# A change to a kernel

A Trainium2 kernel in raw Bass. Each change is traced through the code before it is run; then its result is given, and at the end why.

## The inputs

From the reference program:

~~~python
kernel_name = 'mk_gnn_ffn_d2_gnn_r32_72ac20'
~~~

The reference program's inputs, by name, type and shape:

~~~text
x: float32 [3125, 256]
src: int32 [50000]
dst: int32 [50000]
edge_type_8: int32 [50000]
L0_gnn_basis: float32 [4, 256, 256]
L0_gnn_w_comp: float32 [8, 4]
L0_gnn_bias: float32 [256]
L0_ffn_router_w: float32 [8, 256]
L0_ffn_w1: float32 [8, 682, 256]
L0_ffn_w2: float32 [8, 256, 682]
L0_ffn_w3: float32 [8, 682, 256]
L1_gnn_W_root: float32 [256, 256]
L1_gnn_W_neigh: float32 [256, 256]
L1_gnn_b: float32 [256]
L1_ffn_router_w: float32 [8, 256]
L1_ffn_w1: float32 [8, 256, 256]
L1_ffn_b1: float32 [8, 256]
L1_ffn_w2: float32 [8, 256, 256]
L1_ffn_b2: float32 [8, 256]
~~~

## The kernel

This version passes the check below. Parts that the changes do not touch are left out, as marked.

~~~python
from contextlib import ExitStack
import concourse.bass as bass
from concourse import mybir
F32 = mybir.dt.float32
F16 = mybir.dt.float16
I32 = mybir.dt.int32
ALU = mybir.AluOpType
ACT = mybir.ActivationFunctionType
AX_X = mybir.AxisListType.X
P = 128
N, D = 3125, 256
T = -(-N // P)
NP = T * P
E = 50000
C = 392
NREL, NBASES = 8, 4
KS = 416
X, TOPK = 8, 2
H0 = 682
HH = H0 // 2
HC = 114
NHC = -(-H0 // HC)
CM = TOPK * T
KM = 56
EPS = 1e-5
SKIP = 1.0e6
PACK = 32768
SB = 14
C_SCAT = (224, C)
PB = 4
HALF_BITS = 11
COUNT_1, COUNT_2 = 3, 12
PERM_FROM = 17
GB = 8
# ... lines 35 to 51 stand in the diff
        def sem(name):
            return ctx.enter_context(nc.semaphore(name))
        x = sb("x", [P, T, D])
        hn = sb("hn", [P, T, D])
# ... lines 56 to 66 stand in the diff
        rw = sb("rw", [P, 2, 2, X])
        wc = sb("wc", [P, NBASES])
        gidx = sb("gidx", [P, KS], I32)
        lists = sb("lists", [P, 2 * KS], I32)
        packed, gloc_i = lists[:, 0:KS], lists[:, KS:2 * KS]
        lg = lists[:, 0:4 * T * X].bitcast(F32).rearrange("p (i t e) -> p i t e", i=4, t=T)
        gloc = sb("gloc", [P, KS])
# ... lines 74 to 76 left out
        place = sb("place", [P, 2, C], I32)
        load = sb("load", [P, 2, C], I32)
        block_of = sb("block_of", [1, 2, KS // BPW], I32)
        expert_of = sb("expert_of", [1, KM], I32)
        stg_place = sb("stg_place", [P, 2, SB], I32)
        stg_load = sb("stg_load", [P, 2, SB], I32)
        stg_g = sb("stg_g", [P, 2, GB], I32)
        stats = sb("stats", [P, T, 6])
        mean = sb("mean", [P, T])
        rstd = sb("rstd", [P, T])
        upto = sb("upto", [P, T + 1])
        cnt = sb("cnt", [P, 4, T])
        cnt_i = sb("cnt_i", [P, T], I32)
        hT = sb("hT", [P, 2, 2, P])
        gates = sb("gates", [P, TOPK, T])
# ... lines 92 to 98 stand in the diff
        def at(off, *shape, dt=F32, parts=P):
            n = 1
            for d in shape:
                n *= d
            n = n // 2 if dt == F16 else n
            assert off + n <= ARENA
            v = arena[0:parts, off:off + n]
            if dt != F32:
                v = v.bitcast(dt)
            names = "abc"[:len(shape)]
            if len(shape) > 1:
                v = v.rearrange(f"p ({' '.join(names)}) -> p {' '.join(names)}", **dict(zip(names[:-1], shape)))
            return v
        hot_sort, scan_sort = at(0, T, C, dt=F16), at(T * C, T, C)
        hot_flat, scan_flat = at(0, T * C, dt=F16), at(T * C, T * C)
        basis_sb = [at(k * T * C, NREL, NBASES, D) for k in range(2)]
        w_rel = at(2 * T * C, 2, NREL, D)
        o = 2 * T * C + 2 * NREL * D
        rel_out = at(o, 2, NREL * D)
        raw = at(o, 3, C, dt=I32)
# ... lines 119 to 125 stand in the diff
        count_h = at(o, KS + P, dt=F16)
        count_cols, count_rows = count_h[:, 0:KS], count_h[:, KS:KS + P]
        o += (KS + P) // 2
        CP = C - C_SCAT[0]
        row_of, col_of, part_a, part_b = (at(o + i * CP, CP) for i in range(4))
        part_i = at(o + 4 * CP, CP, dt=I32)
        w13 = at(0, 4, X * H0)
# ... lines 133 to 138 left out
        xs = hnf[:, 0:XB * D].rearrange("p (j d) -> p j d", j=XB)
        o = XB * D
        xsT = hnf[:, o:o + 512].rearrange("p (j k d) -> p j k d", j=2, k=2)
        ys = hnf[:, o + 512:o + 1024].rearrange("p (j d) -> p j d", j=2)
        hid = hnf[:, o + 1024:o + 1024 + H0]
        o += 1024 + H0
        hidT = hnf[:, o:o + 2 * NHC * P].rearrange("p (j k d) -> p j k d", j=2, k=NHC)
        o += 2 * NHC * P
# ... lines 147 to 152 stand in the diff
        acch = at(o, T, 2 * D)
        o += T * 2 * D
        g1 = at(T * (2 * D + 1), 2 * GB, D + 1)
        gath.append([g1[:, b, :] for b in range(2 * GB)])
        hot.append(at(T * (2 * D + 1) + 2 * GB * (D + 1), 2 * GB, P))
        gath.append([at(o + b * 2 * D, 2 * D) for b in range(GB)] +
# ... lines 159 to 161 left out
        w_root, w_neigh, bias1 = at(o, 2, D), at(o + 2 * D, 2, D), at(o + 4 * D, D, parts=1)
        e1w1, e1w2 = at(CM * D, 2, X * D), at(CM * D + 2 * X * D, 2, X * D)
        e1b = at(CM * D + 4 * X * D, 2, X * D, parts=1)
        acc = [acc0[:, :, :], accx, acch]
        width = [D, D + 1, 2 * D]
        ps = ctx.enter_context(nc.psum_tensor("ps", [P, 8, 512], F32))
# ... lines 168 to 175 stand in the diff
        word_out, words_in, perm_out, permuted = map(sem, "word_out words_in perm_out permuted".split())
        scattered = [sem("scattered0"), sem("scattered1")]
        stat_out = sem("stat_out")
        var_out, std_out, normed, turned, turned_in, routed = map(
            sem, "var_out std_out normed turned turned_in routed".split())
        w_rel_out, rel_mm, rel_copied = map(sem, "w_rel_out rel_mm rel_copied".split())
        rel_stored = [sem("rel_stored0"), sem("rel_stored1")]
        gathered = [[sem(f"gathered{l}_{b}") for b in range(2 * GB)] for l in range(3)]
        hot_out = [sem(f"hot_out{l}") for l in range(3)]
        summed = [sem(f"summed{l}") for l in range(3)]
        added = [sem(f"added{l}") for l in range(3)]
# ... lines 187 to 200 stand in the diff
            if isinstance(value, int):
                if value > 0:
                    eng.wait_ge(semaphore, value)
            else:
                eng.wait_ge(semaphore, value)
                eng.sem_inc(passed[e], 1)
        def pairs(eng, body):
            for t in range(3):
                body(t, t % 2)
            with eng.Fori(1, T // 2) as i:
                body(i * 2 + 1, 1)
                body(i * 2 + 2, 0)
        def rounds(eng, n, body):
            body(0)
            with eng.Fori(1, n) as i:
                body(i)
        block = ctx.enter_context(nc.Block())
        @block.sync
        def _(sp):
            full = (T - 1) * P
# ... lines 221 to 223 left out
            sp.dma_start(small[:, :], a["c_small"]).then_inc(consts_in, 16)
            sp.dma_start(starts[:, :], a["c_starts"]).then_inc(consts_in, 16)
            sp.dma_start(count_h, a["c_count"]).then_inc(consts_in, 16)
            sp.wait_ge(zero_set, 1)
            sp.dma_start(x[:, 0:T - 1, :], a["x"][0:full, :].rearrange("(t p) d -> p t d", p=P)
                         ).then_inc(x_in, 16)
            sp.dma_start(x[0:N - full, T - 1, :], a["x"][full:N, :]).then_inc(x_in, 16)
# ... lines 231 to 236 left out
            for k in range(2):
                for r in range(NREL):
                    sp.dma_start(basis_sb[k][r::NREL, :, :, :].rearrange("p a b c -> p a (b c)"),
                                 bases[k * P // NREL:(k + 1) * P // NREL]).then_inc(basis_in[k], 16)
            sp.wait_ge(pad_set, 2)
# ... lines 242 to 257 stand in the diff
            def load_list(l):
                for h in range(2):
                    sp.wait_ge(scattered[h], 16 * sum(C_SCAT[0:l + 1]) // 2)
                sp.dma_start(packed, sorted_edges[l][:, :].rearrange("(p k) o -> p (k o)", p=P)
# ... lines 262 to 264 left out
            sp.wait_ge(edges_placed, 2)
            sp.wait_ge(rel_mm, 4 * T)
            for e in range(X):
                sp.wait_ge(added[0], (e + 1) * (KS // 2 // X))
# ... lines 269 to 316 stand in the diff
            sp.wait_ge(out_stored, 32)
# ... lines 318 to 345 stand in the diff
                        hold("pool", pool, staged_g[l], i * 2 + (h + 1))
                        for b in range(GB):
                            pool.indirect_dma_start(
                                gath[l][h * GB + b][:, 0:D], None, table[:, :],
# ... lines 350 to 385 stand in the diff
                act.wait_ge(var_out, n)
                act.activation(rstd[:, :], rstd[:, :], ACT.Sqrt).then_inc(std_out, 1)
            def turn(n, used, per=1, base=0):
                def body(t, j):
                    hold("act", act, turned, t + (n * T + 1))
                    if not isinstance(t, int) or t >= 2:
                        hold("act", act, used, (t - 1) * per + base)
                    act.copy(hT[:, j, :, :].rearrange("p k d -> p (k d)"), ps[:, 6 + j, 0:D]).then_inc(turned_in, 1)
                return body
            def rel_part(t, j):
                turn(0, rel_mm, 4)(t, j)
                hold("act", act, rel_stored[j], (t - j) * 8)
                for g in range(4):
                    hold("act", act, rel_mm, t * 4 + g + 1)
                    act.copy(rel_out[:, j, g * 512:(g + 1) * 512], ps[:, g, :]).then_inc(rel_copied, 1)
            def softmax_exp(n):
                act.wait_ge(lgm_out, n)
                act.activation(lg[:, 1, :, :], lg[:, 1, :, :], ACT.Exp).then_inc(exp_out, 1)
            def experts(l):
                g = l * KM
                def xsT_copy(k, j):
                    hold("act", act, xs_turned, k + (g + 1))
                    hold("act", act, h_mm, k + (g - 1))
                    act.copy(xsT[:, j, :, :].rearrange("p k d -> p (k d)"), ps[:, 5, 0:D]).then_inc(xsT_in, 1)
                def slot(k, j, last=False):
# ... lines 411 to 415 left out
                    else:
                        hold("act", act, hid_turned, k + g)
                        act.activation(hid[:, 0:D], ps[:, 0, 0:D], ACT.Gelu).then_inc(hid_out, 1)
# ... lines 419 to 436 left out
            def root_part(t, j):
                turn(2, root_mm)(t, j)
                hold("act", act, root_mm, t + 1)
                act.copy(root[:, bass.ds(t, 1), :], ps[:, j:j + 1, 0:D]).then_inc(root_out, 1)
            def neigh_part(t, j):
                turn(3, neigh_mm)(t, j)
                hold("act", act, pre_out, t + 1)
                act.activation(root[:, bass.ds(t, 1), :], root[:, bass.ds(t, 1), :], ACT.Relu).then_inc(h_out, 1)
            def stage(l, first=True, rest=True):
# ... lines 446 to 449 left out
                def body(i):
                    for h in range(2):
                        if not isinstance(i, int):
                            hold("act", act, summed[l], i * (2 * GB) + (h - 1) * GB)
                        act.copy(stg_g[:, h, 0:GB], gidx[:, bass.ds((i * 2 + h) * GB, GB)]).then_inc(staged_g[l], 1)
                        if l == 2 and h == 1:
                            squares(i, 0)
                        elif l == 2 and not isinstance(i, int):
                            squares(i - 1, 1)
# ... lines 459 to 487 left out
        def _(pe):
            pe.wait_ge(consts_in, 64)
            pe.wait_ge(set_pool, 1)
# ... lines 491 to 495 left out
            def turned_tiles(n, source, use):
                def turn(t):
                    if t >= 2:
                        pe.wait_ge(turned_in, n * T + t - 1)
                    for k in range(2):
                        last = pe.transpose(ps[:, 6 + t % 2, k * P:(k + 1) * P], source(t, k), ident)
                    last.then_inc(turned, 1)
# ... lines 503 to 510 left out
            def rel_tile(t, j):
                for g in range(4):
                    if t:
                        pe.wait_ge(rel_copied, 4 * (t - 1) + g + 1)
                    for k in range(2):
                        last = pe.matmul(ps[:, g, :], hT[:, j, k, :],
                                         w_rel[:, k, 2 * g:2 * g + 2, :].rearrange("p a b -> p (a b)"),
                                         start=(k == 0), stop=(k == 1))
                    last.then_inc(rel_mm, 1)
# ... lines 520 to 525 left out
            def permute(first, end):
                n = CP // PB // 2
                def body(i):
                    for h in range(2):
                        hold("pe", pe, perm_out, i * 2 + (h + 1))
                        for b in range(h * PB, (h + 1) * PB):
                            for part in range(2):
                                last = pe.matmul(ps[:, 4 + part, 0:KS], perm_row[:, b, part, :], perm_col[:, b, :],
                                                 start=(isinstance(i, int) and i == 0 and b == 0),
                                                 stop=(isinstance(i, int) and i == n - 1 and b == 2 * PB - 1))
                            last.then_inc(permuted, 1)
                for i in range(first, end):
                    body(i)
            def router_tile(l):
                def use(t, j):
                    for k in range(2):
                        last = pe.matmul(ps[:, 4, t * X:(t + 1) * X], hT[:, j, k, :], rw[:, l, k, :],
                                         start=(k == 0), stop=(k == 1))
                    last.then_inc(routed, 1)
                return use
            def root_tile(t, j):
                if t >= 2:
                    pe.wait_ge(root_out, t - 1)
                for k in range(2):
                    pe.matmul(ps[:, j, 0:D], hT[:, j, k, :], w_root[:, k, :], start=(k == 0), stop=False)
                pe.matmul(ps[:, j, 0:D], ones[0:1, :], bias1, start=False, stop=True).then_inc(root_mm, 1)
            def neigh_tile(t, j):
                if t >= 2:
                    pe.wait_ge(pre_out, t - 1)
                for k in range(2):
                    last = pe.matmul(ps[:, 2 + j, 0:D], hT[:, j, k, :], w_neigh[:, k, :], start=(k == 0), stop=(k == 1))
                last.then_inc(neigh_mm, 1)
            def edge_sums(l):
                w = width[l]
                def body(i):
                    for h in range(2):
                        hold("pe", pe, hot_out[l], i * 2 + (h + 1))
                        for b in range(h * GB, (h + 1) * GB):
                            hold("pe", pe, gathered[l][b], (i + 1) * 16)
                            if l == 2:
                                hold("pe", pe, squared, i * (2 * GB) + (b + 1))
                            k = i * (2 * GB) + b
                            if not isinstance(i, int) or k >= 8:
                                hold("pe", pe, added[l], k - 7)
# ... lines 570 to 575 stand in the diff
                    hold("pe", pe, xs_in[j], (k - j + XB + g) * (16 // XB))
                    hold("pe", pe, xsT_in, k + g)
                    for c in range(2):
                        last = pe.transpose(ps[:, 5, c * P:(c + 1) * P], xs[:, j, c * P:(c + 1) * P], ident)
                    last.then_inc(xs_turned, 1)
                def hidden(k, j, e):
                    hold("pe", pe, xsT_in, k + (g + 1))
                    hold("pe", pe, hid_out, k + g)
                    if l == 0:
                        for w in range(2):
                            for b in range(2):
                                for c in range(2):
                                    last = pe.matmul(ps[:, 2 * w + b, 0:HH], xsT[:, j, c, :],
                                                     w13[:, 2 * w + c, bass.ds(e * H0 + b * HH, HH)],
                                                     start=(c == 0), stop=(c == 1))
                    else:
# ... lines 592 to 594 left out
                        last = pe.matmul(ps[:, 0, 0:D], ones[0:1, :], e1b[:, 0, bass.ds(e * D, D)],
                                         start=False, stop=True)
                    last.then_inc(h_mm, 1)
                def results(k, j, e):
# ... lines 599 to 602 left out
                    if l == 0:
                        for c in range(NHC):
                            n = min(HC, H0 - c * HC)
                            last = pe.matmul(ps[:, 4, 0:D], hidT[0:n, j, c, :], w2[c][0:n, bass.ds(e * D, D)],
                                             start=(c == 0), stop=(c == NHC - 1))
                    else:
# ... lines 609 to 611 left out
                        last = pe.matmul(ps[:, 4, 0:D], ones[0:1, :], e1b[:, 1, bass.ds(e * D, D)],
                                         start=False, stop=True)
                    last.then_inc(y_mm, 1)
                def hidden_turn(k):
                    hold("pe", pe, hid_out, k + (g + 1))
                    for c in range(NHC if l == 0 else 2):
                        n = min(HC, H0 - c * HC) if l == 0 else P
                        step = HC if l == 0 else P
                        last = pe.transpose(ps[0:n, 6 + c // 4, (c % 4) * P:(c % 4 + 1) * P],
                                            hid[:, c * step:c * step + n], ident)
                    last.then_inc(hid_turned, 1)
# ... lines 623 to 631 left out
                pe.wait_ge(tokens_placed, l + 1)
                if l == 0:
                    pe.wait_ge(w13_in, 64 * X)
# ... lines 635 to 645 left out
                results(KM - 1, 1, expert(KM - 1))
            pe.wait_ge(w_rel_out, 1)
            pe.wait_ge(normed, T)
            turned_tiles(0, hn_half, rel_tile)
            pe.wait_ge(list_ready, 1)
            edge_sums(0)
            pe.wait_ge(rw_in, 16)
# ... lines 653 to 658 stand in the diff
            turned_tiles(2, hn_half, root_tile)
            pe.wait_ge(root_out, T)
            edge_sums(1)
            pe.wait_ge(mean_out, 1)
            turned_tiles(3, lambda t, k: accx[:, t, k * P:(k + 1) * P], neigh_tile)
            edge_sums(2)
# ... lines 665 to 670 stand in the diff
            steps = [0]
            def then(ins):
                steps[0] += 1
                ins.then_inc(dve_step, 1)
                dve.wait_ge(dve_step, steps[0])
            def also(ins):
                steps[0] += 1
                ins.then_inc(dve_step, 1)
            def over_p(row, n):
                return row.unsqueeze(2).to_broadcast([row.shape[0], row.shape[1], n])
            def over_n(row, n):
                return row.unsqueeze(1).to_broadcast([row.shape[0], n, row.shape[1]])
            def rank_items(buckets, b, c, hots, scans, hots_flat, scans_flat, result):
# ... lines 684 to 688 left out
                dve.tensor_tensor(cnt[:, 0, 0:b], upto[:, 1:b + 1], upto[:, 0:b], ALU.subtract).then_inc(ranked, 1)
# ... lines 690 to 734 left out
            def sort_edges(l):
# ... lines 736 to 740 left out
                if l == 0:
# ... lines 742 to 744 left out
                    then(dve.tensor_scalar(part_i, load[:, 0, rest], HALF_BITS, None, ALU.logical_shift_right))
                    then(dve.tensor_copy(part_a, part_i))
                    then(dve.tensor_scalar(part_i, load[:, 0, rest], (1 << HALF_BITS) - 1, None, ALU.bitwise_and))
                    then(dve.tensor_copy(part_b, part_i))
                then(dve.scalar_tensor_tensor(sort_f[:, 0, :], sort_i[:, 1, :], float(KS), sort_i[:, 0, :],
                                              ALU.mult, ALU.add))
                then(dve.tensor_tensor(place[:, l, :], sort_f[:, 0, :], sort_f[:, 1, :], ALU.add))
# ... lines 752 to 758 stand in the diff
                            hold("dve", dve, permuted, i * (2 * PB) + (h - 1) * PB)
                        for b in range(h * PB, (h + 1) * PB):
                            c = bass.ds(i * (2 * PB) + b, 1)
                            dve.tensor_scalar(perm_col[:, b, :], count_cols, col_of[:, c], None, ALU.is_equal)
                            for part, of in enumerate((part_a, part_b)):
                                last = dve.tensor_scalar(perm_row[:, b, part, :], count_rows, row_of[:, c], of[:, c],
                                                         ALU.is_equal, ALU.mult)
                        last.then_inc(perm_out, 1)
# ... lines 767 to 769 left out
            def relation_weights():
                dve.wait_ge(wc_in, 16 * NREL)
                for k in range(2):
                    dve.wait_ge(basis_in[k], 16 * NREL)
# ... lines 774 to 778 left out
            def layer_norm(n):
                U = 5
                with dve.Fori(0, T // U) as i:
                    for u in range(U):
                        t = i * U + u
                        dve.bn_stats(stats[:, bass.ds(t, 1), :].rearrange("p a b -> p (a b)"),
                                     x[:, bass.ds(t, 1), :].rearrange("p a b -> p (a b)")).then_inc(stat_out, 1)
# ... lines 786 to 792 left out
                dve.tensor_scalar(mean[:, :], mean[:, :], 0.5, None, ALU.mult).then_inc(var_out, 1)
                dve.wait_ge(std_out, n)
                then(dve.reciprocal(rstd[:, :], rstd[:, :]))
                with dve.Fori(0, T // U) as i:
                    for u in range(U):
                        t = bass.ds(i * U + u, 1)
                        dve.tensor_scalar(hn[:, t, :], x[:, t, :], mean[:, t], rstd[:, t],
                                          ALU.subtract, ALU.mult).then_inc(normed, 1)
# ... lines 801 to 814 left out
            def edge_sums(l):
                w, lst = width[l], min(l, 1)
                def one_hot(i, h):
# ... lines 818 to 820 left out
                    dve.tensor_tensor(hot[l][:, h * GB:(h + 1) * GB, :], over_n(lane, GB), over_p(nodes, P),
                                      ALU.is_equal).then_inc(hot_out[l], 1)
                def add(i, h):
                    for b in range(h * GB, (h + 1) * GB):
# ... lines 825 to 832 left out
                        dve.tensor_tensor(to, to, ps[:, b % 8:b % 8 + 1, 0:w], ALU.add).then_inc(added[l], 1)
                def body(i):
                    one_hot(i, 0)
                    if not isinstance(i, int):
                        add(i - 1, 1)
                    one_hot(i, 1)
                    add(i, 0)
# ... lines 840 to 842 left out
                dve.wait_ge(added[l], KS)
            def route(l):
# ... lines 845 to 848 left out
                dve.tensor_tensor(flat[1], flat[0], over_p(tops[:, 0, :], X), ALU.subtract).then_inc(lgm_out, 1)
                dve.wait_ge(exp_out, l + 1)
# ... lines 851 to 866 left out
                then(dve.reciprocal(tops[:, 1, :], tops[:, 1, :]))
                then(dve.tensor_tensor(gates[:, :, :], gates[:, :, :], over_n(tops[:, 1, :], TOPK), ALU.mult))
                then(dve.tensor_tensor(choice[:, :, :], choice[:, :, :], over_n(beyond, TOPK), ALU.add))
                ch = choice[:, :, :].rearrange("p a b -> p (a b)")
# ... lines 871 to 881 stand in the diff
                def slot(k, j, first=False):
                    if l == 0:
                        hold("dve", dve, act_out, k + 1)
                        dve.tensor_tensor(hid.rearrange("p (b h) -> p b h", b=2), hid.rearrange("p (b h) -> p b h", b=2),
                                          ps[:, 2:4, 0:HH], ALU.mult).then_inc(hid_out, 1)
# ... lines 887 to 894 left out
                def result(k, j):
                    hold("dve", dve, y_mm, k + (g + 1))
                    hold("dve", dve, ys_stored[j], (k - j + g) * 8)
                    dve.tensor_copy(ys[:, j, :], ps[:, 4, 0:D]).then_inc(y_out, 1)
                slot(0, 0, first=True)
                slot(1, 1)
                with dve.Fori(1, KM // 2) as i:
                    slot(i * 2, 0)
                    slot(i * 2 + 1, 1)
# ... lines 904 to 920 stand in the diff
            relation_weights()
            sort_edges(0)
            sort_edges(1)
# ... lines 924 to 943 left out
            dve.tensor_tensor(accx[:, :, 0:D], accx[:, :, 0:D], over_p(deg[:, 1, :], D), ALU.mult).then_inc(mean_out, 1)
            dve.wait_ge(root_out, T)
            for t in range(T):
                dve.memset(acch[:, t, :], 0.0).then_inc(zeroed, 1)
                dve.wait_ge(neigh_mm, t + 1)
                dve.tensor_tensor(root[:, t, :], root[:, t, :], ps[:, 2 + t % 2, 0:D], ALU.add).then_inc(pre_out, 1)
# ... lines 950 to 952 left out
            dve.wait_ge(h_out, T)
            dve.wait_ge(h_stored, 16 * T // TG)
# ... lines 955 to 958 left out
            dve.tensor_tensor(g, g, over_p(deg[:, 1, :], D), ALU.mult).then_inc(gg_out, 1)
# ... lines 960 to 963 left out
            dve.wait_ge(normed, 4 * T)
# ... lines 965 to 968 left out
def kernel(**inputs):
# ... lines 970 to 972 left out
    def c(name):
        return np.ascontiguousarray(inputs[name])
    def edges(name, fill):
        v = np.full(P * C, fill, np.int32)
        v[:E] = inputs[name]
        return v.reshape(P, C)
    i = np.arange(P)
# ... lines 980 to 993 stand in the diff
        "rw": np.ascontiguousarray(rw.reshape(2, X, 2, P).transpose(3, 0, 2, 1)),
        "w1": np.ascontiguousarray(c("L0_ffn_w1").transpose(0, 2, 1)),
        "w3": np.ascontiguousarray(c("L0_ffn_w3").transpose(0, 2, 1)),
        "w2": np.ascontiguousarray(c("L0_ffn_w2").transpose(0, 2, 1)),
        "W_root": c("L1_gnn_W_root"), "W_neigh": c("L1_gnn_W_neigh"),
        "e1w1": c("L1_ffn_w1"), "e1b1": c("L1_ffn_b1").reshape(1, X * D),
        "e1w2": c("L1_ffn_w2"), "e1b2": c("L1_ffn_b2").reshape(1, X * D),
# ... lines 1001 to 1008 left out
~~~

## The check

Each version is built for the chip and then run in the instruction-level simulator with its race detector on. The run must end, and the outputs must be finite and agree with the reference within bounds. A version can fail by a data race, a semaphore race, a deadlock, NaN or inf, wrong values, a read of memory that it has not written, or a refusal by the build. The simulator fills memory that was never written with NaN and refuses most reads of bytes that still belong to an earlier tile.

## Change 1, to the kernel above

~~~diff
--- before.py
+++ after.py
@@ -35,17 +35,16 @@
 BPW = 4
 TG = 5
 XB = 4
-BG = 10
+SCAT_EARLY = 2
 assert C * P >= E and all(c % (2 * SB) == 0 and (C - c) % (2 * PB) == 0 for c in C_SCAT) and KS % (2 * GB) == 0 and GB % BPW == 0
 assert KS >= (E + T * (P - 1)) // P and KM >= (N * TOPK + X * (P - 1)) // P and T % 2 and KM % 2 == 0
 assert T ** BPW < 1 << 24 and P * PACK + N * NREL < 1 << 24 and NP * NREL <= PACK
 def program(nc, a, out):
     rel_table = nc.dram_tensor("rel_table", [NP * NREL, D], F32)
-    x_table = nc.dram_tensor("x_table", [NP, D], F32)
+    hn_tables = [nc.dram_tensor(f"hn_table{i}", [NP, D], F32) for i in range(3)]
     h_table = nc.dram_tensor("h_table", [NP, D], F32)
     sorted_edges = [nc.dram_tensor(f"sorted_edges{l}", [P * KS, 1], I32) for l in range(2)]
-    tok_in = nc.dram_tensor("tok_in", [KM * P, D], F32)
-    tok_out = nc.dram_tensor("tok_out", [KM * P, D], F32)
+    results = nc.dram_tensor("results", [CM * P, D], F32)
     with ExitStack() as ctx:
         def sb(name, shape, dt=F32):
             return ctx.enter_context(nc.sbuf_tensor(name, shape, dt))
@@ -56,11 +55,13 @@
         consts = sb("consts", [P, 3 * P])
         ident, below, lane = (consts[:, i * P:(i + 1) * P] for i in range(3))
         ones = sb("ones", [P, P])
-        small = sb("small", [P, T + 2 * X + T])
+        small = sb("small", [P, T + 2 * X + T + CM])
+        choice_id = small[:, 2 * T + 2 * X:]
         iota_t, iota_x, iota_x8 = small[:, 0:T], small[:, T:T + X], small[:, T + X:T + 2 * X]
         beyond = small[:, T + 2 * X:2 * T + 2 * X]
-        starts = sb("starts", [P, KM + BPW])
-        tok_starts, word_starts = starts[0:1, 0:KM], starts[:, KM:]
+        starts = sb("starts", [P, 2 * KM + BPW])
+        tok_starts, word_starts = starts[0:1, 0:KM], starts[:, KM:KM + BPW]
+        slot_no = starts[:, KM + BPW:]
         slot_word = sb("slot_word", [P, 2, BPW])
         slot_word_i = sb("slot_word_i", [P, 2], I32)
         bias0 = sb("bias0", [P, D])
@@ -92,7 +93,11 @@
         tops = sb("tops", [P, 2, T])
         choice = sb("choice", [P, TOPK, T])
         rank = sb("rank", [P, CM])
-        tplace = sb("tplace", [P, 2, CM], I32)
+        place_i = sb("place_i", [P, 2, CM], I32)
+        place_f = sb("place_f", [P, 2, CM])
+        tok_rows = sb("tok_rows", [P, KM + XB, 2], I32)
+        stg_tok = sb("stg_tok", [P, XB, 2], I32)
+        slot_tok = sb("slot_tok", [P, 3, KM])
         deg = sb("deg", [P, 2, T])
         ARENA = 4 * X * H0 + (NHC - 1) * X * D
         arena = sb("arena", [P, ARENA])
@@ -119,7 +124,6 @@
         work_i = at(o + 3 * C, 3, C, dt=I32)
         work_f = at(o + 6 * C, 2, C)
         o += 2 * NREL * D
-        zeros = at(o, 8 * D)
         perm_row = at(o, 2 * PB, 2, P, dt=F16)
         perm_col = at(o + 2 * PB * P, 2 * PB, KS, dt=F16)
         o += 2 * PB * P + PB * KS
@@ -147,6 +151,8 @@
         w2b = hnf[:, o:o + X * D]
         w2 = [w2a[:, k, :] for k in range(NHC - 1)] + [w2b]
         y_back = at(0, CM, D)
+        hot_rows = [at(o, CM, P) for o in (4 * X * H0, 0)]
+        hot_cols = [at(o + CM * P, CM, KM) for o in (4 * X * H0, 0)]
         root = at(0, T, D)
         accx = at(T * D, T, D + 1)
         o = T * (2 * D + 1)
@@ -168,8 +174,8 @@
         edges_in, consts_in, x_in, wc_in, bias_in, rw_in = map(
             sem, "edges_in consts_in x_in wc_in bias_in rw_in".split())
         basis_in = [sem("basis_in0"), sem("basis_in1")]
-        set_pool, pad_set, zero_set, lists_init, tok_init = map(
-            sem, "set_pool pad_set zero_set lists_init tok_init".split())
+        set_pool, pad_set, zero_set, lists_init = map(
+            sem, "set_pool pad_set zero_set lists_init".split())
         dve_step, ranked, counted, edges_placed, tokens_placed = map(
             sem, "dve_step ranked counted edges_placed tokens_placed".split())
         staged, list_in, list_ready = map(sem, "staged list_in list_ready".split())
@@ -187,14 +193,16 @@
         staged_g = [sem(f"staged_g{l}") for l in range(3)]
         squared, zeroed = sem("squared"), sem("zeroed")
         w13_in, w2_in, e1_in, wl_in = map(sem, "w13_in w2_in e1_in wl_in".split())
-        lgm_out, exp_out, sent = map(sem, "lgm_out exp_out sent".split())
+        lgm_out, exp_out, hots_out, tok_permuted, tok_staged = map(
+            sem, "lgm_out exp_out hots_out tok_permuted tok_staged".split())
+        hn_stored = [sem(f"hn_stored{i}") for i in range(3)]
         xs_in = [sem(f"xs_in{j}") for j in range(XB)]
         xs_turned, xsT_in, h_mm, act_out, hid_out, hid_turned, hidT_act, hidT_dve, y_mm, y_out = map(
             sem, "xs_turned xsT_in h_mm act_out hid_out hid_turned hidT_act hidT_dve y_mm y_out".split())
         ys_stored = [sem("ys_stored0"), sem("ys_stored1")]
-        back = [sem(f"back{g}") for g in range(CM // BG)]
-        combined, combined_all, x_stored, root_mm, root_out, mean_out, neigh_mm, pre_out, h_out, h_stored = map(
-            sem, "combined combined_all x_stored root_mm root_out mean_out neigh_mm pre_out h_out h_stored".split())
+        back = [sem(f"back{g}") for g in range(CM // TG)]
+        combined, combined_all, root_mm, root_out, mean_out, neigh_mm, pre_out, h_out, h_stored = map(
+            sem, "combined combined_all root_mm root_out mean_out neigh_mm pre_out h_out h_stored".split())
         gg_out, tanh_out, graph_done, out_stored = map(sem, "gg_out tanh_out graph_done out_stored".split())
         passed = {e: sem(f"passed_{e}") for e in ("sp", "pool", "act", "dve", "pe")}
         def hold(e, eng, semaphore, value):
@@ -242,16 +250,6 @@
             for l, pad in ((0, packed), (1, gloc_i)):
                 sp.dma_start(sorted_edges[l][:, :].rearrange("(p k) o -> p (k o)", p=P), pad
                              ).then_inc(lists_init, 16)
-            sp.wait_ge(zero_set, 2)
-            rows = 8
-            tok_p = tok_in[:, :].rearrange("(p r) d -> p (r d)", p=P)
-            for q in range(KM // rows):
-                sp.dma_start(tok_p[:, q * rows * D:(q + 1) * rows * D], zeros[:, 0:rows * D]).then_inc(tok_init, 16)
-            def store_rel(t, j):
-                hold("sp", sp, rel_copied, t * 4 + 4)
-                sp.dma_start(rel_table[bass.ds(t * (P * NREL), P * NREL), :].rearrange("(p r) d -> p (r d)", r=NREL),
-                             rel_out[:, j, :]).then_inc(rel_stored[j], 16)
-            pairs(sp, store_rel)
             for l in range(2):
                 sp.wait_ge(word_out, l + 1)
                 sp.dma_start(block_of[0:1, l, :], slot_word_i[0:KS // BPW, l:l + 1]).then_inc(words_in, 16)
@@ -269,48 +267,47 @@
                 for i, name in enumerate(("w1", "w1", "w3", "w3")):
                     sp.dma_start(w13[:, i, e * H0:(e + 1) * H0], a[name][e, (i % 2) * P:(i % 2 + 1) * P, :]
                                  ).then_inc(w13_in, 16)
-            sp.wait_ge(added[0], KS)
+            def store_table(table, rows, ready, past, stored):
+                for t in range(0, T, TG):
+                    sp.wait_ge(ready, past + t + TG)
+                    sp.dma_start(table[t * P:(t + TG) * P, :].rearrange("(t p) d -> p t d", p=P),
+                                 rows[:, t:t + TG, :]).then_inc(stored, 16)
+            def load_results(l):
+                for j in range(2):
+                    sp.wait_ge(ys_stored[j], 16 * (KM // 2) * (l + 1))
+                for c in range(0, CM, TG):
+                    whole = TG - 1 if (c + TG) % T == 0 else TG
+                    sp.dma_start(y_back[:, c:c + whole, :], results[c * P:(c + whole) * P, :].rearrange("(t p) d -> p t d", p=P)
+                                 ).then_inc(back[c // TG], 16)
+                    if whole < TG:
+                        at_ = (c + whole) * P
+                        sp.dma_start(y_back[0:N - full, c + whole, :], results[at_:at_ + N - full, :]
+                                     ).then_inc(back[c // TG], 16)
+            store_table(hn_tables[0], hn, normed, T, hn_stored[0])
+            sp.wait_ge(tok_permuted, 1)
             for k in range(NHC):
                 n = min(HC, H0 - k * HC)
                 if k == NHC - 1:
-                    sp.wait_ge(sent, 16 * CM)
+                    sp.wait_ge(tokens_placed, 1)
+                    sp.wait_ge(hn_stored[0], 16 * T // TG)
                 sp.dma_start(w2[k][0:n, :].rearrange("p (e d) -> p e d", e=X),
                              a["w2"][:, k * HC:k * HC + n, :].rearrange("e h d -> h e d")).then_inc(w2_in, 16)
-            def slots(l):
-                sp.wait_ge(sent, 16 * CM * (l + 1))
-                def load(k, j):
-                    sp.dma_start(xs[:, j, :], tok_in[bass.ds(k * P, P), :]).then_inc(xs_in[j], 16)
-                def store(k, j):
-                    hold("sp", sp, y_out, k + (l * KM + 1))
-                    sp.dma_start(tok_out[bass.ds(k * P, P), :], ys[:, j % 2, :]).then_inc(ys_stored[j % 2], 16)
-                for j in range(XB):
-                    load(j, j)
-                with sp.Fori(0, KM // XB - 1) as i:
-                    for j in range(XB):
-                        store(i * XB + j, j)
-                        hold("sp", sp, xs_turned, i * XB + (j + 1 + l * KM))
-                        load(i * XB + (j + XB), j)
-                for j in range(XB):
-                    store(KM - XB + j, j)
-            slots(0)
             load_list(1)
+            load_results(0)
             sp.wait_ge(combined_all, 1)
             for name, w in (("W_root", w_root), ("W_neigh", w_neigh)):
                 sp.dma_start(w, a[name].rearrange("(k p) d -> p k d", p=P)).then_inc(wl_in, 16)
             sp.dma_start(bias1, a["bias1"]).then_inc(wl_in, 16)
-            for table, rows, ready, past, stored in ((x_table, hn, normed, 2 * T, x_stored),
-                                                     (h_table, root, h_out, 0, h_stored)):
-                for t in range(0, T, TG):
-                    sp.wait_ge(ready, past + t + TG)
-                    sp.dma_start(table[t * P:(t + TG) * P, :].rearrange("(t p) d -> p t d", p=P),
-                                 rows[:, t:t + TG, :]).then_inc(stored, 16)
+            store_table(hn_tables[1], hn, normed, 2 * T, hn_stored[1])
+            store_table(h_table, root, h_out, 0, h_stored)
             sp.wait_ge(graph_done, 1)
             for k in range(2):
                 for name, w in (("e1w1", e1w1), ("e1w2", e1w2)):
                     sp.dma_start(w[:, k, :].rearrange("p (e h) -> p e h", e=X),
                                  a[name][:, k * P:(k + 1) * P, :].rearrange("e c h -> c e h")).then_inc(e1_in, 16)
                 sp.dma_start(e1b[:, k, :], a[f"e1b{k + 1}"]).then_inc(e1_in, 16)
-            slots(1)
+            store_table(hn_tables[2], hn, normed, 3 * T, hn_stored[2])
+            load_results(1)
             sp.wait_ge(combined_all, 2)
             sp.dma_start(out[0:full, :].rearrange("(t p) d -> p t d", p=P), x[:, 0:T - 1, :]).then_inc(out_stored, 16)
             sp.dma_start(out[full:N, :], x[0:N - full, T - 1, :]).then_inc(out_stored, 16)
@@ -318,28 +315,30 @@
         @block.gpsimd
         def _(pool):
             pool.memset(x[:, T - 1, :], 0.0).then_inc(zero_set, 1)
-            pool.memset(zeros, 0.0).then_inc(zero_set, 1)
             pool.memset(ones[:, :], 1.0).then_inc(set_pool, 1)
             pool.memset(packed, 0).then_inc(pad_set, 1)
             pool.memset(gloc_i, P * PACK + N).then_inc(pad_set, 1)
-            halves = [0]
-            def scatter_edges(l):
+            BEFORE = (0, C_SCAT[0] // SB // 2)
+            def scatter_half(l, i, h):
+                hold("pool", pool, scattered[h], (i + BEFORE[l]) * (16 * SB))
+                at_ = bass.ds((i * 2 + h) * SB, SB)
+                pool.tensor_copy(stg_place[:, h, :], place[:, l, at_]).then_inc(staged, 1)
+                pool.tensor_copy(stg_load[:, h, :], load[:, l, at_]).then_inc(staged, 1)
+                hold("pool", pool, staged, ((i + BEFORE[l]) * 2 + h + 1) * 2)
+                def scatter(b):
+                    pool.indirect_dma_start(
+                        sorted_edges[l][:, :], bass.IndirectOffsetOnAxis(ap=stg_place[:, h, b:b + 1], axis=0),
+                        stg_load[:, h, b:b + 1], None, bounds_check=P * KS - 1, oob_is_err=False,
+                    ).then_inc(scattered[h], 16)
+                return scatter
+            def scatter_edges(l, n):
                 pool.wait_ge(edges_placed, l + 1)
-                base = halves[0]
                 def body(i):
                     for h in range(2):
-                        hold("pool", pool, scattered[h], (i + base // 4) * (16 * SB))
-                        at_ = bass.ds((i * 2 + h) * SB, SB)
-                        pool.tensor_copy(stg_place[:, h, :], place[:, l, at_]).then_inc(staged, 1)
-                        pool.tensor_copy(stg_load[:, h, :], load[:, l, at_]).then_inc(staged, 1)
-                        hold("pool", pool, staged, (i * 2 + h + 1) * 2 + base)
+                        scatter = scatter_half(l, i, h)
                         for b in range(SB):
-                            pool.indirect_dma_start(
-                                sorted_edges[l][:, :], bass.IndirectOffsetOnAxis(ap=stg_place[:, h, b:b + 1], axis=0),
-                                stg_load[:, h, b:b + 1], None, bounds_check=P * KS - 1, oob_is_err=False,
-                            ).then_inc(scattered[h], 16)
-                rounds(pool, C_SCAT[l] // SB // 2, body)
-                halves[0] += C_SCAT[l] // SB * 2
+                            scatter(b)
+                rounds(pool, n, body)
             def gather(l, table):
                 def body(i):
                     for h in range(2):
@@ -350,36 +349,56 @@
                                 bass.IndirectOffsetOnAxis(ap=stg_g[:, h, b:b + 1], axis=0),
                             ).then_inc(gathered[l][h * GB + b], 16)
                 rounds(pool, KS // GB // 2, body)
-            def send_tokens(l):
+            def slots(l):
+                g = l * KM
                 pool.wait_ge(tokens_placed, l + 1)
-                for c in range(CM):
-                    pool.indirect_dma_start(
-                        tok_in[:, :], bass.IndirectOffsetOnAxis(ap=tplace[:, 0, c:c + 1], axis=0),
-                        hn[:, c % T, :], None, bounds_check=KM * P - 1, oob_is_err=False).then_inc(sent, 16)
-            def bring_back(l):
-                for j in range(2):
-                    pool.wait_ge(ys_stored[j], 16 * (KM // 2) * (l + 1))
-                for c in range(CM):
-                    pool.indirect_dma_start(
-                        y_back[:, c, :], None, tok_out[:, :],
-                        bass.IndirectOffsetOnAxis(ap=tplace[:, 1, c:c + 1], axis=0)).then_inc(back[c // BG], 16)
+                pool.wait_ge(hn_stored[2 * l], 16 * T // TG)
+                def tokens_in(index, j):
+                    pool.indirect_dma_start(xs[:, j, :], None, hn_tables[2 * l][:, :],
+                                            bass.IndirectOffsetOnAxis(ap=index, axis=0)).then_inc(xs_in[j], 16)
+                def body(i, edges=False, last=False):
+                    for j in range(XB):
+                        k = i * XB + j
+                        hold("pool", pool, xs_turned, k + (g + 1))
+                        hold("pool", pool, ys_stored[j % 2], (i * 2 + (j // 2 - 1 + g // 2)) * 16)
+                        pool.tensor_copy(stg_tok[:, j:j + 1, :], tok_rows[:, bass.ds(k + XB, 1), :]
+                                         ).then_inc(tok_staged, 1)
+                        hold("pool", pool, tok_staged, k + (g + 1))
+                        if not last:
+                            tokens_in(stg_tok[:, j, 0:1], j)
+                        if edges:
+                            if j % 2 == 0:
+                                scatter = scatter_half(1, i + SCAT_EARLY, j // 2)
+                            for b in range(SB // 2):
+                                scatter(j % 2 * (SB // 2) + b)
+                        hold("pool", pool, y_out, k + (g + 1))
+                        pool.indirect_dma_start(
+                            results[:, :], bass.IndirectOffsetOnAxis(ap=stg_tok[:, j, 1:2], axis=0), ys[:, j % 2, :],
+                            None, bounds_check=CM * P - 1, oob_is_err=False).then_inc(ys_stored[j % 2], 16)
+                for k in range(XB):
+                    tokens_in(tok_rows[:, k, 0:1], k)
+                n, with_edges = KM // XB, (1 - l) * (C_SCAT[1] // SB // 2 - SCAT_EARLY)
+                body(0, edges=(l == 0))
+                if l == 0:
+                    with pool.Fori(1, with_edges) as i:
+                        body(i, edges=True)
+                with pool.Fori(max(with_edges, 1), n - 1) as i:
+                    body(i)
+                body(n - 1, last=True)
             pool.wait_ge(lists_init, 32)
-            scatter_edges(0)
+            scatter_edges(0, C_SCAT[0] // SB // 2)
             pool.wait_ge(list_ready, 1)
             pool.wait_ge(rel_stored[0], 16 * (T // 2 + 1))
             pool.wait_ge(rel_stored[1], 16 * (T // 2))
             gather(0, rel_table)
-            pool.wait_ge(tok_init, 16 * KM // 8)
-            send_tokens(0)
-            scatter_edges(1)
-            bring_back(0)
+            scatter_edges(1, SCAT_EARLY)
+            slots(0)
             pool.wait_ge(list_ready, 2)
-            pool.wait_ge(x_stored, 16 * T // TG)
-            gather(1, x_table)
+            pool.wait_ge(hn_stored[1], 16 * T // TG)
+            gather(1, hn_tables[1])
             pool.wait_ge(h_stored, 16 * T // TG)
             gather(2, h_table)
-            send_tokens(1)
-            bring_back(1)
+            slots(1)
         @block.scalar
         def _(act):
             def std(n):
@@ -570,6 +589,12 @@
                             pe.matmul(ps[:, b % 8, 0:w], hot[l][:, b, :], gath[l][b][:, 0:w],
                                       start=True, stop=True).then_inc(summed[l], 1)
                 rounds(pe, KS // GB // 2, body)
+            def place_tokens(l):
+                pe.wait_ge(hots_out, l + 1)
+                for c in range(CM):
+                    last = pe.matmul(ps[:, 5, 0:KM], hot_rows[l][:, c, :], hot_cols[l][:, c, :],
+                                     start=(c == 0), stop=(c == CM - 1))
+                last.then_inc(tok_permuted, 1)
             def experts(l):
                 g = l * KM
                 def xs_turn(k, j):
@@ -653,6 +678,7 @@
             pe.wait_ge(normed, 2 * T)
             turned_tiles(1, hn_half, router_tile(0))
             count(3, X)
+            place_tokens(0)
             experts(0)
             pe.wait_ge(normed, 3 * T)
             pe.wait_ge(wl_in, 48)
@@ -665,6 +691,7 @@
             pe.wait_ge(normed, 4 * T)
             turned_tiles(4, hn_half, router_tile(1))
             count(4, X)
+            place_tokens(1)
             experts(1)
         @block.vector
         def _(dve):
@@ -752,7 +779,6 @@
                 dve.sem_inc(edges_placed, 1)
                 slot_blocks(l)
             def permute():
-                dve.wait_ge(tok_init, 16 * KM // 8)
                 def body(i):
                     for h in range(2):
                         if not isinstance(i, int):
@@ -871,11 +897,25 @@
                 m0, m1 = (msort[:, i, :, :] for i in range(2))
                 rank_items(ch, X, CM, m0, m1, m0.rearrange("p a b -> p (a b)"), m1.rearrange("p a b -> p (a b)"),
                            rank[:, :])
-                then(dve.tensor_scalar(tplace[:, 1, :], rank[:, :], 0.0, None, ALU.max))
                 then(dve.tensor_scalar(ch, ch, float(X), SKIP, ALU.is_ge, ALU.mult))
-                then(dve.tensor_tensor(tplace[:, 0, :], rank[:, :], ch, ALU.add))
+                then(dve.tensor_copy(place_i[:, 0, :], rank[:, :]))
+                then(dve.tensor_scalar(place_i[:, 1, :], place_i[:, 0, :], 7, None, ALU.logical_shift_right))
+                then(dve.tensor_scalar(place_i[:, 0, :], place_i[:, 0, :], P - 1, None, ALU.bitwise_and))
+                then(dve.tensor_copy(place_f[:, :, :], place_i[:, :, :]))
+                then(dve.tensor_tensor(place_f[:, 1, :], place_f[:, 1, :], ch, ALU.add))
+                also(dve.tensor_tensor(hot_rows[l], over_n(lane, CM), over_p(place_f[:, 0, :], P), ALU.is_equal))
+                then(dve.tensor_tensor(hot_cols[l], over_n(slot_no, CM), over_p(place_f[:, 1, :], KM), ALU.is_equal))
+                dve.tensor_tensor(hot_cols[l], hot_cols[l], over_p(choice_id, KM), ALU.mult).then_inc(hots_out, 1)
                 cm2 = msort[0:1, :, :, :].rearrange("p j a b -> p (j a b)")[:, 0:KM * X]
                 slot_experts(X, KM, cm2, expert_of[:, :])
+                dve.wait_ge(tok_permuted, l + 1)
+                ids, empty, back_to = (slot_tok[:, i, :] for i in range(3))
+                then(dve.tensor_copy(ids, ps[:, 5, 0:KM]))
+                then(dve.tensor_scalar(empty, ids, 0.0, SKIP, ALU.is_equal, ALU.mult))
+                also(dve.scalar_tensor_tensor(tok_rows[:, XB:, 1], ids, -1.0, empty, ALU.add, ALU.add))
+                then(dve.tensor_scalar(back_to, ids, NP + 1.0, float(NP), ALU.is_ge, ALU.mult))
+                then(dve.scalar_tensor_tensor(back_to, ids, -1.0, back_to, ALU.add, ALU.subtract))
+                then(dve.tensor_scalar(tok_rows[:, 0:KM, 0], back_to, 0.0, None, ALU.max))
                 dve.sem_inc(tokens_placed, 1)
             def experts(l):
                 g = l * KM
@@ -904,17 +944,19 @@
                 result(KM - 1, 1)
             def combine(l):
                 for c in range(CM):
-                    if c % BG == 0:
-                        dve.wait_ge(back[c // BG], 16 * BG * (l + 1))
+                    if c % TG == 0:
+                        parts = 2 if (c + TG) % T == 0 else 1
+                        dve.wait_ge(back[c // TG], 16 * parts * (l + 1))
                     if c >= T:
                         dve.wait_ge(combined, l * CM + c - T + 1)
-                    t = c % T
-                    dve.scalar_tensor_tensor(x[:, t, :], y_back[:, c, :], gates[:, c // T, t:t + 1], x[:, t, :],
+                    t, n = c % T, P if (c + 1) % T else N - (T - 1) * P
+                    dve.scalar_tensor_tensor(x[0:n, t, :], y_back[0:n, c, :], gates[0:n, c // T, t:t + 1], x[0:n, t, :],
                                              ALU.mult, ALU.add).then_inc(combined, 1)
                 dve.wait_ge(combined, (l + 1) * CM)
                 dve.sem_inc(combined_all, 1)
             dve.wait_ge(consts_in, 64)
             then(dve.memset(upto[:, :], 0.0))
+            then(dve.memset(tok_rows[:, :, :], 0))
             read_edges()
             dve.wait_ge(x_in, 32)
             layer_norm(1)
@@ -980,14 +1022,16 @@
     tiles = np.arange(T)
     small = np.concatenate([
         np.broadcast_to(tiles, (P, T)), np.broadcast_to(np.arange(X), (P, X)), np.broadcast_to(np.arange(X) + X, (P, X)),
-        np.where(tiles[None, :] * P + i[:, None] >= N, 100, 0)], 1).astype(np.float32)
+        np.where(tiles[None, :] * P + i[:, None] >= N, 100, 0),
+        np.arange(CM)[None, :] * P + i[:, None] + 1], 1).astype(np.float32)
     rw = np.stack([c("L0_ffn_router_w"), c("L1_ffn_router_w")])
     arrays = {
         "x": c("x"), "src": edges("src", NP), "dst": edges("dst", NP), "et": edges("edge_type_8", 0),
         "c_mats": np.concatenate([np.eye(P), i[:, None] < i[None, :], np.broadcast_to(i, (P, P))], 1).astype(np.float32),
         "c_small": small,
         "c_starts": np.concatenate([np.broadcast_to(np.arange(KM), (P, KM)),
-                                    i[:, None] * BPW + np.arange(BPW)], 1).astype(np.float32) * P,
+                                    i[:, None] * BPW + np.arange(BPW), np.broadcast_to(np.arange(KM) / P, (P, KM))],
+                                   1).astype(np.float32) * P,
         "c_count": np.broadcast_to(np.concatenate([np.arange(KS), i]), (P, KS + P)).astype(np.float16),
         "basis": c("L0_gnn_basis").reshape(NBASES * D, D), "w_comp": c("L0_gnn_w_comp"),
         "bias0": c("L0_gnn_bias").reshape(1, D), "bias1": c("L1_gnn_b").reshape(1, D),
~~~

### Trace

1. The diff, hunk by hunk.
- Constants and DRAM: `BG` goes and `SCAT_EARLY = 2` comes. `x_table`, `tok_in` and `tok_out` go; `hn_tables` (3) and `results` `[CM * P, D]` come.
- SBUF: `small` grows by CM and `starts` by KM. `tplace` goes; `place_i`, `place_f`, `tok_rows`, `stg_tok` and `slot_tok` come.
- Arena: `zeros` goes; `hot_rows` and `hot_cols` come.
- Semaphores: `tok_init`, `sent` and `x_stored` go; `hots_out`, `tok_permuted`, `tok_staged` and `hn_stored` come; `back` is grouped by TG.
- SP, first hunk: the `zero_set` 2 wait, the `tok_in` fill, and `store_rel` with `pairs(sp, store_rel)` are removed.
- SP, second hunk: `store_table` and `load_results` come; `slots` goes.
- Pool: the zeros memset goes; `scatter_half` and a new `slots` with indirect gather and scatter come.
- PE: `place_tokens` writes PSUM bank 5.
- DVE: the `tok_init` wait goes; the token placement arithmetic, the `combine` groups and the `tok_rows` memset change.
- Host: `c_small` and `c_starts` get extra columns.

2. Widths and host arrays. T = 25, CM = 50, KM = 56. `small` is 25 + 16 + 25 + 50 = 116 columns, and the host concatenates T, X, X, T, CM = 116. `starts` is 2 * 56 + 4 = 116, and the host gives 56 + 4 + 56; the last part is `np.arange(KM) / P` scaled by P, so `slot_no` is 0..55. Both close.

3. Space. New SBUF bytes per partition: 200 + 224 + 400 (`place_f`) + 480 + 32 + 672 = 2008, while `place_i` replaces `tplace` at equal size. The printed large tensors are the arena, (21824 + 10240) * 4 = 128256, and `x` and `hn` at 25600 each; some lines of allocation are left out, so the full total cannot be formed, and growth is small. In the arena `hot_rows[0]` starts at 21824 and `hot_cols[0]` ends at 21824 + 6400 + 2800 = 31024, below 32064. No refusal follows.

4. Removed fill. Does any printed wait still want `tok_init` or `zero_set` 2? The pool wait and the wait in `permute` are deleted with it. `sp.wait_ge(zero_set, 1)` is still met by the memset of `x[:, T - 1, :]`. `permute` writes `perm_row` where `zeros` used to lie, and no DMA from `zeros` remains to race with it. Closes.

5. Removed `store_rel`. The deleted lines include `sp.dma_start(rel_table[...], rel_out[:, j, :]).then_inc(rel_stored[j], 16)` and `pairs(sp, store_rel)`. The question is whether another added line takes over the store. The Pool additions write `sorted_edges`, `xs` and `results`; the new SP helper `store_table` is called with `hn_tables[0]`, `h_table`, `hn_tables[1]` and `hn_tables[2]`. No `+` line names `rel_table` as destination, and no `+` line increments `rel_stored`.
 Left-out lines are unchanged by the diff. A second store hidden there would already have incremented these semaphores in the version before, alongside `store_rel`, whose own count fits the waits exactly: 13 even tiles and 12 odd tiles give 13 * 16 = 208 and 12 * 16 = 192, the values `16 * (T // 2 + 1)` and `16 * (T // 2)`. So nothing left over supplies them.

6. Who still waits on `rel_stored`? The Activation function `rel_part` keeps `hold("act", act, rel_stored[j], (t - j) * 8)`. At t = 0, j = 0 the value is 0, and `hold` skips an integer that is not positive. At t = 1, j = 1 it is 0 again. At t = 2, j = 0 it is 16, so `eng.wait_ge(rel_stored[0], 16)` is issued and the semaphore stays at 0. A middle trip, t = 12, would need 96, and the last, t = 24, would need 192. Activation stops at t = 2 once it reaches this function.
 Pool has two waits of its own in the printed context: `pool.wait_ge(rel_stored[0], 16 * (T // 2 + 1))` needs 208 and `pool.wait_ge(rel_stored[1], 16 * (T // 2))` needs 192. They precede `gather(0, rel_table)` unconditionally.

7. Spread. With Activation stopped at t = 2, `rel_copied` stands at 8. PE finishes `rel_tile` at t = 2, whose waits `4 * (t - 1) + g + 1` reach 8, then at t = 3 needs 9 and stops. `rel_mm` therefore never reaches 4 * T = 100, and SP stops at `sp.wait_ge(rel_mm, 4 * T)`. Pool, after `scatter_edges(0, 14)` and `list_ready`, stops at 208 if it has not stopped earlier. `added[0]` never rises, because `gathered[0]` is never incremented. All paths end in waits with no producer, independent of timing.

8. Could a race be met before that? Up to this point the changed code that runs is the `tok_rows` memset, inside `then`, which waits for its completion, and `scatter_edges(0)`. Its `staged` value is `((i + 0) * 2 + h + 1) * 2`: 2, 4 on the first trip, 30, 32 at i = 7, against two increments per half. `scattered[h]` is waited at i * 224, where 14 scatters of 16 give 224 per trip; the staging buffers are reused only after their half has landed. The Trainium skill's DMA page says only the full 16 means landed, and the waits ask for every full count. No early race appears.

9. Remaining places, never reached. `place_tokens` waits `hots_out`, and DVE reads bank 5 only after `tok_permuted`. `w2` loads wait `tok_permuted` before overwriting `hot_rows[0]`. In Pool `slots`, with_edges = 14 - 2 = 12 for l = 0, so edge halves i + 2 run 2..13, complete. `load_results` covers 10 groups; the groups ending at c = 25 and 50 use two DMAs, matching `parts = 2`. The store of `hn_tables[0]` is awaited (16 * 5) before `xs` overwrites `hn`. These close on the printed lines.

10. Weighing. One fault is certain on every schedule: the only producer of `rel_stored` was deleted along with the token fill, while its waits on Activation and Pool remain. `rel_table` would also be unwritten, but the gather that reads it stands behind the 208 wait, so that read is never made. The forecast is a hang in the relation phase, with Pool certainly and Activation at its third tile waiting for ever.

Verdict before the run: it deadlocks (chance of passing: 2 in 100).

### Result

The version deadlocked.

~~~text
DeadlockException: Deadlock detected!
simulate(): machine quiescent with 19 timeline(s) still parked — deadlock:
  core 0 I-1725: parked on SemWait { wait: SyncWait { sync_type: semaphore, id: 136, ant_name: Some("rel_stored0"), wait_mode: sem_ge_imm, wait_value: Some(16), wait_reg: None }, receive_overhead_ns: 4 }
  core 0 I-2420: parked on SemWait { wait: SyncWait { sync_type: semaphore, id: 131, ant_name: Some("turned_in"), wait_mode: sem_ge_imm, wait_value: Some(4), wait_reg: None }, receive_overhead_ns: 12 }
  core 0 I-244: parked on SemWait { wait: SyncWait { sync_type: semaphore, id: 115, ant_name: Some("edges_placed"), wait_mode: sem_ge_imm, wait_value: Some(1), wait_reg: None }, receive_overhead_ns: 35 }
  core 0 I-7459: parked on SemWait { wait: SyncWait { sync_type: semaphore, id: 114, ant_name: Some("counted"), wait_mode: sem_ge_imm, wait_value: Some(1), wait_reg: None }, receive_overhead_ns: 7 }
[cut]
~~~

## Trying a fix

Steps 5 and 6 found this fault: the message parks on `rel_stored0` at 16, Activation's wait at t = 2, and change 1 deleted `store_rel`. `turned_in` at 4 is PE's turn of t = 5, so it stops there rather than at step 7's `rel_copied` wait. The message is cut.

~~~diff
--- before.py
+++ after.py
@@ -251,4 +251,9 @@
                 sp.dma_start(sorted_edges[l][:, :].rearrange("(p k) o -> p (k o)", p=P), pad
                              ).then_inc(lists_init, 16)
+            def store_rel(t, j):
+                hold("sp", sp, rel_copied, t * 4 + 4)
+                sp.dma_start(rel_table[bass.ds(t * (P * NREL), P * NREL), :].rearrange("(p r) d -> p (r d)", r=NREL),
+                             rel_out[:, j, :]).then_inc(rel_stored[j], 16)
+            pairs(sp, store_rel)
             for l in range(2):
                 sp.wait_ge(word_out, l + 1)
~~~

The stores return at their old place on SP, after the list padding and before the `word_out` waits. They give 208 and 192, the counts that Pool asks for, and fill `rel_table` before its gather. The token fill stays removed. The risk is a second fault in the new token path, which the hang hid; its printed counts, bank 5 uses and arena reuses appear ordered, though some arena tiles are left out. Chance of passing: 88 in 100.

The patched version passed the check.

The run confirms that `store_rel` and its call are enough for the check; the patched version was not run on a chip. The patch cures the fault and gives up nothing of the token path. Correction: "`turned_in` at 4 is PE's turn of t = 5" guesses at left-out lines. The turn at t = 5 asks for 4, but so would a wait for the fourth `hT` copy before `rel_tile` at t = 3, which is likelier.

## Why change 1 failed

The rule comes from the code: a wait needs an increment that can reach its value. Before the change, `pairs(sp, store_rel)` supplied it after each tile's copies, so `rel_out` was reused only after its store and `rel_table` was filled before `gather(0, rel_table)`. A chip would hang as well; the Trainium skill's hang page lists unsatisfiable semaphore waits as a usual cause (not run).

The trace in hindsight. The forecast was right, and steps 5 and 6 decided it.

Step 7 is wrong downstream. PE "at t = 3 needs 9 and stops": it parks on a `turned_in` wait instead, and part of `turned_tiles` was left out. "SP stops at `sp.wait_ge(rel_mm, 4 * T)`": `sp.wait_ge(edges_placed, 2)` comes earlier, and `edges_placed` is below 1. "All paths end in waits with no producer": only `rel_stored` has lost its producer; the other waits are consequences. The call it names as `scatter_edges(0, 14)` is also wrong: `C_SCAT[0] // SB // 2` is 224 // 14 // 2 = 8 rounds, as step 8's i = 7 implies; 14 is the count for the second list.

Step 8 lists `scatter_edges(0)` as code "that runs": Pool is parked at that call's first wait, I-244, so those counts were never exercised in the failing run. The pass of the patched version covers the early-race and space doubts in the simulator.

To carry over. When a change removes a block for one purpose, check each semaphore increment and table write inside it against the waits and reads that remain, especially for an unrelated store deleted with it.
